# A change to a kernel

A Trainium2 kernel in raw Bass for eight cores. Each change is traced through the code before it is run; then its result is given, and at the end why.

## The inputs

From the reference program:

~~~python
kernel_name = 'mk_vit_tower_d2_tok_img768_r4_a6e4ff'
~~~

The reference program's inputs, by name, type and shape, before any split over the cores:

~~~text
x: float32 [32, 3, 96, 96]
L0_tok_W: float32 [192, 3, 16, 16]
L0_tok_b: float32 [192]
L0_attn_w_qkv: float32 [192, 576]
L0_attn_tab_vk: float32 [30, 16]
L0_attn_tab_hk: float32 [30, 16]
L0_attn_tab_vv: float32 [30, 16]
L0_attn_tab_hv: float32 [30, 16]
L0_attn_w_proj: float32 [192, 192]
L0_attn_b_proj: float32 [192]
L0_ffn_P: float32 [8, 192, 16]
L0_ffn_C: float32 [8, 64, 16]
L0_ffn_W1: float32 [8, 64, 16, 32]
L0_ffn_b1: float32 [8, 64, 32]
L0_ffn_W2: float32 [8, 64, 32, 16]
L0_ffn_b2: float32 [8, 64, 16]
L0_ffn_G1: float32 [128, 64]
L0_ffn_g1b: float32 [64]
L0_ffn_G2: float32 [64, 192]
L0_ffn_g2b: float32 [192]
L1_attn_norm_scale: float32 [192]
L1_attn_norm_bias: float32 [192]
L1_attn_W_attn: float32 [192, 576]
L1_attn_b_attn: float32 [576]
L1_attn_W_proj: float32 [192, 192]
L1_attn_b_proj: float32 [192]
L1_attn_sinks: float32 [12]
L1_attn_rezero: float32 [1]
L1_ffn_w_in: float32 [1024, 192]
L1_ffn_g_in: float32 [192]
L1_ffn_w_out: float32 [192, 512]
L1_ffn_g_out: float32 [512]
~~~

## The kernel

This version passes the check below. Parts that the changes do not touch are left out, as marked.

~~~python
import concourse.bass as bass
from concourse import mybir
from contextlib import ExitStack
F32, BF16 = mybir.dt.float32, mybir.dt.bfloat16
ACT, ALU, AX = mybir.ActivationFunctionType, mybir.AluOpType, mybir.AxisListType
CORES = 8
ALL_IMAGES, SIDE, PATCH = 32, 96, 16
IMAGES = ALL_IMAGES // CORES
GRID = SIDE // PATCH
TOK = GRID * GRID
NT = IMAGES * TOK
PER = 2
GROUPS = IMAGES // PER
GT = PER * TOK
E = 192
EC = E // 2
HEADS, HD = 12, 16
HP = 32
HG = HEADS // 4
QW = 64
NTW = (IMAGES - 1) * TOK + QW
PK = 3 * PATCH * PATCH // 128
ROWS, COLS = 7, 5
S_, R_, M_, H_, TOPK, G_ = 8, 16, 64, 32, 4, 64
# ... lines 25 to 28 left out
W1_COLS = M_ * H_ + S_ * M_ * H_ // (S_ * R_)
EBLK = M_ // 32
# ... lines 31 to 34 left out
W_PARTS, Z_PARTS = (0, 1, 0, 1, 0, 2), (0, 0, 1, 1, 2, 0)
PRODUCTS = len(W_PARTS)
BIAS_ROW = R_ * PRODUCTS
STACK = BIAS_ROW + 3
MAIN, QUAD = 128, 32
LEFT = NT - MAIN
HALVES = 2
HH = S_ // HALVES
VH = HH + 1
W1_CHUNKS = 4
W_CHUNKS, W_CHUNK, W_FROM, W_AT = 4, 512, 6, 10
def spread(ap, axis, n):
    ap = ap.unsqueeze(axis)
    shape = list(ap.shape)
    shape[axis] = n
# ... lines 50 to 55 left out
    return 2 * (j % 2) + j // 2
def position_classes(ap):
    v = images(ap)
# ... lines 59 to 64 stand in the diff
        self.nc, self.ps, self.banks, self.ident, self.src, self.xnT = nc, ps, banks, ident, src, xnT
        self.scale, self.bias = scale, bias
        self.stats, self.mean_var = sb(f"{tag}_stats", [GT, GROUPS, 6]), sb(f"{tag}_mean_var", [GT, GROUPS, 2])
        self.rstd, self.xn = sb(f"{tag}_rstd", [GT, GROUPS]), sb(f"{tag}_xn", [GT, GROUPS, E])
        self.steps, self.rooted, self.inverted, self.normed = (sem(f"{tag}_{n}") for n in
                                                               ("steps", "rooted", "inverted", "normed"))
        self.turned, self.copied = sem(f"{tag}_turned"), sem(f"{tag}_copied")
    def token_stats(self, dve, ready, p):
        dve.wait_ge(ready, p + 1)
        self.nc.vector.bn_stats(self.stats[:, p, :], self.src[:, p, :]).then_inc(self.steps, 1)
    def token_mean_var(self, dve, p):
        dve.wait_ge(self.steps, 2 * p + 1)
        self.nc.vector.bn_aggr(self.mean_var[:, p, :], self.stats[:, p, :]).then_inc(self.steps, 1)
    def normalise(self, dve, p):
# ... lines 79 to 81 left out
        self.nc.vector.tensor_scalar(self.xn[:, p, :], self.src[:, p, :], self.mean_var[:, p, 0:1],
                                     self.rstd[:, p:p + 1], ALU.subtract, ALU.mult).then_inc(self.normed, 1)
    def vector(self, dve, ready, make):
# ... lines 85 to 88 left out
        dve.wait_ge(self.steps, 2)
# ... lines 90 to 100 left out
    def scalar_roots(self, act):
        for p in range(GROUPS):
            act.wait_ge(self.steps, 2 * p + 2)
# ... lines 104 to 113 left out
    def scalar(self, act, p):
        act.wait_ge(self.turned, p + 1)
        turned = self.turned_rows(p)
        if self.scale is None:
            self.nc.scalar.copy(self.xnT[0:EC, :, group(p)], turned).then_inc(self.copied, 1)
# ... lines 119 to 129 left out
    def await_tokens(self, eng):
        eng.wait_ge(self.copied, GROUPS)
class Attention:
    BANK = (0, 4)
    def __init__(self, nc, tag, sem, sb, ps, ident, QT, KT, va, UT, start, sinks=None):
        self.nc, self.ps, self.ident, self.QT, self.KT, self.va, self.UT = nc, ps, ident, QT, KT, va, UT
# ... lines 136 to 141 left out
        self.steps, self.exp_ready = sem(f"{tag}_softmax_steps"), sem(f"{tag}_exp")
# ... lines 143 to 145 left out
        self.n = 0
    def gpsimd(self, pool):
        for p in range(GROUPS):
# ... lines 149 to 157 stand in the diff
                for j in range(4):
# ... lines 159 to 165 stand in the diff
        for n in range(HEADS // 2):
            pair = self.probs[p][:, n * 128:(n + 1) * 128]
            out = self.ps[:, self.BANK[p] + n // 4, n % 4 * 128:(n % 4 + 1) * 128]
            last = self.nc.tensor.transpose(out, pair, self.ident[:, :])
# ... lines 170 to 192 left out
    def shift(self, dve, p):
        nc, top = self.nc, self.top[:, p, :]
        dve.wait_ge(self.scored, p + 1)
        nc.vector.reduce_max(self.by_head(top), self.scores_of(p), AX.X).then_inc(self.steps, 1)
        self.n += 1
        dve.wait_ge(self.steps, self.n)
        if self.sinks is not None:
            nc.vector.tensor_tensor(top, top, self.sinks[:, :], ALU.max).then_inc(self.steps, 1)
            self.n += 1
            dve.wait_ge(self.steps, self.n)
# ... lines 203 to 216 left out
    def normalise(self, dve, p):
# ... lines 218 to 231 left out
        nc.vector.tensor_tensor(self.probs_of(p), self.probs_of(p), spread(self.by_head(den), 3, TOK),
                                ALU.mult).then_inc(self.probs_ready, 1)
    def copy_turned(self, eng, copy, p, half):
        eng.wait_ge(self.turned, 2 * p + half + 1)
        first, last = 4 * half, (4, HEADS // 2)[half]
        copy(self.pt[p][:, first:last, :].rearrange("k n q -> k (n q)"),
             self.ps[:, self.BANK[p] + half, 0:(last - first) * 128]).then_inc(self.turned_copied, 1)
    def copy_sums(self, eng, copy, p, half):
        eng.wait_ge(self.summed, p + 1)
        rows = slice(64 * half, 64 * (half + 1))
        copy(self.UT[rows, :, group(p)], self.ps[rows, self.BANK[p] + 2 + half, 0:HG * GT].rearrange(
            "f (g q) -> f g q", g=HG)).then_inc(self.sums_copied, 1)
    def vector(self, dve, values_copied, sums_alone=False):
        copy = self.nc.vector.tensor_copy
# ... lines 246 to 254 left out
    def scalar(self, act, copy_values, meanwhile=None, sums_alone=False):
        copy = self.nc.scalar.copy
# ... lines 257 to 268 left out
    def await_sums(self, eng, p):
        eng.wait_ge(self.sums_copied, 2 * p + 2)
def free_size(shape):
    n = 1
    for k in shape[1:]:
        n *= k
# ... lines 275 to 284 stand in the diff
    "w2": ("W2",),
    "ffn": ("gb_in", "gb_out", "w_in", "w_out"),
    "attention1": ("wq1", "wk1", "wv1", "rope_q", "rope_k", "fold", "mask1", "sinks", "norm_scale", "norm_bias", "wp1",
                   "bp1", "rezero"),
}
X_LOADS = [(0, 1), (1, 2), (2, 4), (4, PK)]
EARLY_PACKS = ("w1", "qkv0", "places0", "keys0", "sums0")
def program(nc, ins, shapes, ins_types, out):
    with ExitStack() as ctx:
        def sem(name):
            return ctx.enter_context(nc.semaphore(name))
        def allocator(stack):
            return lambda name, shape, dt=F32: stack.enter_context(nc.sbuf_tensor(name, shape, dt))
        sb, opening, closing = allocator(ctx), ExitStack(), ExitStack()
        early, late = allocator(opening), allocator(closing)
        ps = ctx.enter_context(nc.psum_tensor("banks", [128, 8, 512], F32))
        held, tiles, loaded = {}, {}, {}
        def hold(pack, sb):
            members = PACKS[pack]
            loaded[pack], tiles[pack] = sem(f"loaded_{pack}"), []
            for dt, tail in ((F32, "f"), (BF16, "b")):
                names = [n for n in members if ins_types[n] == dt]
                if names:
# ... lines 308 to 311 left out
                    for n in names:
                        shape, size = shapes[n], free_size(shapes[n])
# ... lines 314 to 320 left out
        def load(eng, pack):
            for tile, src in tiles[pack]:
                eng.dma_start(tile[:], src).then_inc(loaded[pack], 16)
        def await_pack(eng, pack):
            eng.wait_ge(loaded[pack], 16 * len(tiles[pack]))
        for pack in PACKS:
            if pack not in EARLY_PACKS:
                hold(pack, sb)
        ident = held["ident"]
# ... lines 330 to 337 left out
        sums_cleared, w_measured = sem("w_sums_cleared"), sem("w_measured")
        w_scaled, w_rounded = sem("w_scaled"), sem("w_rounded")
        zeros, zeros_ready = sb("zeros", [128, 512], BF16), sem("zeros_ready")
# ... lines 341 to 349 stand in the diff
        z_parts = [sb(f"z_part{n}", [128, NT], BF16) for n in range(3)]
        z_stack = sb("z_parts_by_row", [STACK, S_, NT], BF16)
        z_ones, z_done, z_ready = sem("z_bias_rows"), sem("z_product"), sem("z_ready")
# ... lines 353 to 357 left out
        best_ready, wanted_ready, e_centred = sem("best_ready"), sem("wanted_ready"), sem("expert_scores_centred")
        marked_ready, e_exp, weighed = sem("scores_marked_ready"), sem("expert_exp_ready"), sem("experts_weighed")
        best_centred, best_exp_ready = sem("best_centred"), sem("best_exp_ready")
        share_steps, e_shared = sem("share_steps"), sem("expert_exp_shared")
        w_cut = [sem(f"weight_parts_cut{h}") for h in range(HALVES)]
# ... lines 363 to 368 left out
        norm1 = LayerNorm(nc, "ln1", sem, sb, ps, (3, 4), ident, held["eps"][0:GT, 0:1], h1, xnT1)
        for pack in EARLY_PACKS:
            if pack != "w1":
                hold(pack, early)
        emb = early("x_and_tok_w", [128, PK, NT + E])
# ... lines 374 to 393 stand in the diff
        sc, marked = late("expert_scores", [128, HALVES, VH, W]), late("scores_marked", [128, HALVES, VH, W])
        best, wanted = late("best", [128, HALVES, VH, 8]), late("wanted", [128, HALVES, VH, 8])
        ex, best_exp = late("expert_exp", [128, HALVES, VH, M_]), late("best_exp", [128, HALVES, VH, TOPK])
        total = late("exp_total", [128, HALVES, VH])
        w_rest = late("weight_rest", [128, HALVES, VH * M_])
        w_parts = late("weight_parts", [128, HALVES, VH * EBLK, 3, 32], BF16)
# ... lines 400 to 403 left out
        norm2 = LayerNorm(nc, "ln2", sem, late, ps, (3, 4), ident, held["eps"][0:GT, 0:1], h2, xnT2[:, :, 0:NT], held["norm_scale"],
                          held["norm_bias"])
        attn1 = Attention(nc, "a1", sem, late, ps, ident, QT1, KT1, va1, UT1,
# ... lines 407 to 429 left out
        up_done, silu_ready, y_ready, y_squared = (sem("f_up_product"), sem("f_silu"), sem("f_y_ready"),
                                                   sem("f_y_squared"))
        y_steps, y_quantised, y_turned, y_copied = (sem("f_y_steps"), sem("f_y_quantised"), sem("f_y_turned"),
                                                    sem("f_y_copied"))
# ... lines 434 to 439 stand in the diff
            blk, j = divmod(rest, HH)
            return half, j, row + 8 * blk, row
# ... lines 442 to 451 left out
        def turned_parts(bank):
            return ps[0:96, bank, :].bitcast(BF16)[:, 0:VH * MAIN].rearrange("m (j t) -> m j t", t=MAIN)
# ... lines 454 to 458 left out
        def stay_warm(n, bank):
            for _ in range(n):
                nc.tensor.matmul(ps[:, bank, :], zeros[:, 0:128], zeros[:, :], start=True, stop=True)
# ... lines 462 to 473 left out
        def cut_weights(eng, ops, h):
            parts, left = w_parts[:, h, :, :, :], by_block(w_rest[:, h, :])
            eng.wait_ge(weighed, h + 1)
            ops.tensor_copy(parts[:, :, 0, :], weights_flat(h)).then_inc(w_cut[h], 1)
            eng.wait_ge(w_cut[h], 1)
            ops.tensor_tensor(left, weights_flat(h), parts[:, :, 0, :], ALU.subtract).then_inc(w_cut[h], 1)
            eng.wait_ge(w_cut[h], 2)
            ops.tensor_copy(parts[:, :, 1, :], left).then_inc(w_cut[h], 1)
            eng.wait_ge(w_cut[h], 3)
            ops.tensor_tensor(parts[:, :, 2, :], left, parts[:, :, 1, :], ALU.subtract).then_inc(w_cut[h], 1)
        def preload(function, column):
            nc.scalar.activation(act_junk[0:1, column:column + 1], zeros[0:1, 0:1], function)
# ... lines 486 to 518 stand in the diff
                for p in range(GROUPS):
# ... lines 520 to 526 stand in the diff
                stay_warm(5, 7)
                both = 2
                for k, p in ([(k, p) for k in range(both) for p in range(GROUPS)]
                             + [(k, p) for p in range(GROUPS) for k in range(both, PK)]):
                    for n, (lo, hi) in enumerate(X_LOADS):
                        if lo == k and p == 0:
                            pe.wait_ge(emb_loaded[n], 16)
                    last = nc.tensor.matmul(ps[0:GT, p, 0:E], emb[:, k, group(p)], emb[:, k, NT:NT + E],
# ... lines 535 to 544 stand in the diff
                for bank, w, done in ((4, "wq0", q0_done), (5, "wk0", k0_done)):
                    for g in range(HG):
                        for a in range(2):
                            last = nc.tensor.matmul(ps[0:held[w].shape[3], bank, g * NT:(g + 1) * NT], held[w][:, a, g, :],
                                                    xnT0[:, a, 0:NT], start=a == 0, stop=a == 1)
                    last.then_inc(done, 1)
                def values(xnT, w, done):
                    for b in range(IMAGES):
                        for odd in range(2):
                            for a in range(2):
                                last = nc.tensor.matmul(
                                    ps[QW * odd:QW * (odd + 1), VBANK, VCOL + b * EC:VCOL + (b + 1) * EC], xnT[:, a, b * TOK:b * TOK + QW],
                                    w[:, a, odd * EC:(odd + 1) * EC], start=a == 0, stop=a == 1)
                    last.then_inc(done, 1)
                def by_classes(matrices, src, bank, done):
                    out = head_columns(bank, matrices.shape[2])
                    for n, (cols, to) in enumerate(zip(position_classes(src), position_classes(out))):
                        last = nc.tensor.matmul(to, matrices[:, n, :], cols, start=n == 0, stop=n == CLASSES - 1,
# ... lines 563 to 576 stand in the diff
                    attn0.turn(pe, p)
                    stay_warm(2, attn0.sums_bank(p))
                    pe.wait_ge(v0_ready, 1)
                    attn0.weighted_sums(pe, p)
                    stay_warm((4, 2)[p], (0, 5)[p])
                await_pack(pe, "sums0")
                for p in range(GROUPS):
                    attn0.await_sums(pe, p)
# ... lines 585 to 594 left out
                await_pack(pe, "choice")
# ... lines 596 to 607 left out
                for h in range(HALVES):
                    nc.tensor.matmul(ps[:, SBANK[h], 0:HALF], zT[:, 0:MAIN], held["C"][:, h * HALF:(h + 1) * HALF],
                                     start=True, stop=True)
                    for j in range(HH):
                        last = nc.tensor.matmul(ps[QUAD * j:QUAD * (j + 1), SBANK[h], HALF:HALF + M_], zT[:, MAIN:MAIN + QUAD],
                                                held["C"][:, (HH * h + j) * M_:(HH * h + j + 1) * M_], start=True, stop=True)
# ... lines 614 to 634 stand in the diff
                    for odd in range(2):
                        for q in range(S_ // 2):
                            rows = slice(QUAD * q, QUAD * (q + 1))
                            last = nc.tensor.matmul(ps[0:BIAS_ROW, q, odd * NT:(odd + 1) * NT],
# ... lines 639 to 646 stand in the diff
                    if t >= 3:
                        pe.wait_ge(gelu_done, t - 2)
                    for u in triple(t):
# ... lines 650 to 681 left out
                def second(c4):
                    first_unit = 4 * c4
                    half = first_unit // HU
                    to = ps[:, 7, half * NT:(half + 1) * NT]
# ... lines 686 to 691 left out
                    for u in range(first_unit, first_unit + 4):
                        _, j, _, _ = unit(u)
                        last = nc.tensor.matmul(to[HP * j:HP * j + R_, :], held["W2"][:, u * R_:(u + 1) * R_],
                                                hidden[:, at_unit(u):at_unit(u) + NT], start=False,
                                                stop=u % HU >= HU - 4, skip_group_check=True)
                    last.then_inc(y_done, 1)
# ... lines 698 to 704 stand in the diff
                await_pack(pe, "experts")
                await_pack(pe, "w2")
                for i in range(SEXTETS):
# ... lines 708 to 732 left out
                await_pack(pe, "attention1")
# ... lines 734 to 742 left out
                nc.tensor.matmul(head_columns(4), held["fold"][:, :], k1_roped[:, :], start=True, stop=True).then_inc(
# ... lines 744 to 772 left out
                for p in range(GROUPS):
                    pe.wait_ge(x_copied, p + 1)
                    for n in (1, 0):
                        for a in range(2):
# ... lines 777 to 783 stand in the diff
                        last = nc.tensor.transpose(bank_bf16(128, 2 + p, 4 * GT)[:, a * GT:(a + 1) * GT],
                                                   yq[:, p, a * 128:(a + 1) * 128], held["identb"][0:GT, 0:GT])
                    last.then_inc(y_turned, 1)
                    pe.wait_ge(y_copied, p + 1)
                    for a in range(4):
                        last = nc.tensor.matmul(ps[0:GT, p, 0:E], yqT[p][:, a * GT:(a + 1) * GT], w_q[1][:, a, :],
                                                start=a == 0, stop=a == 3)
# ... lines 791 to 796 stand in the diff
                norm0.scalar_roots(act)
# ... lines 798 to 806 stand in the diff
                    nc.scalar.copy(va[:, :, :, 0:HD], ps[:, VBANK, VCOL:VCOL + IMAGES * EC].rearrange(
                        "k (b h d) -> k b h d", b=IMAGES, d=HD)).then_inc(ready, 1)
                def values0():
# ... lines 810 to 813 left out
                nc.scalar.copy(OT0[0:32, :, :].rearrange("f g t -> f (g t)"), head_columns(0)[0:32, :]).then_inc(o0_ready, 1)
                preload(ACT.Sqrt, 7)
                norm1.scalar_roots(act)
                for p in range(GROUPS):
# ... lines 818 to 828 stand in the diff
                    act.wait_ge(e_centred, h + 1)
                    nc.scalar.activation(ex[:, h, :, :], ex[:, h, :, :], ACT.Exp).then_inc(e_exp, 1)
                    if h == 0:
                        act.wait_ge(z_stacked, 1)
                        nc.scalar.copy(z_stack[0:BIAS_ROW, :, :].rearrange("k (q s) t -> k q (s t)", s=2),
                                       ps[0:BIAS_ROW, 0:S_ // 2, 0:2 * NT]).then_inc(z_copied, 1)
                preload(ACT.Gelu_apprx_tanh, 1)
                for t in range(TRIPLES):
# ... lines 837 to 842 left out
                    if t == W_FROM:
                        await_pack(act, "ffn")
                        act.wait_ge(sums_cleared, 2)
                    if t >= W_FROM and (t - W_FROM) % 2 == 0 and (t - W_FROM) // 2 < len(WEIGHT_CHUNKS):
                        k, c = WEIGHT_CHUNKS[(t - W_FROM) // 2]
                        flat = held[("w_in", "w_out")[k]].rearrange("p a n -> p (a n)")
                        cols = slice(c * W_CHUNK, min((c + 1) * W_CHUNK, flat.shape[1]))
                        nc.scalar.activation(w_q[k][:, :, :].rearrange("p a n -> p (a n)")[:, cols], flat[:, cols], ACT.Abs,
                                             accum_out=w_sums[0:flat.shape[0], k, c:c + 1]).then_inc(w_measured, 1)
# ... lines 852 to 855 left out
                await_pack(act, "attention1")
# ... lines 857 to 860 left out
                nc.scalar.copy(KT1[:, :], head_columns(4)).then_inc(k1_ready, 1)
# ... lines 862 to 869 left out
                def copy_x(p):
                    act.wait_ge(x_turned, p + 1)
                    nc.scalar.copy(xqT[p][:, :], bank_bf16(EC, 2 + p, 2 * GT)).then_inc(x_copied, 1)
# ... lines 873 to 877 left out
                def squares(p):
                    act.wait_ge(y_ready, p + 1)
# ... lines 880 to 890 left out
                                     scale=1.0 / FF).then_inc(y_rooted, 1)
                for p in range(GROUPS):
                    act.wait_ge(y_turned, p + 1)
# ... lines 894 to 899 stand in the diff
                def embedded(p):
                    dve.wait_ge(tok_done, p + 1)
# ... lines 902 to 913 stand in the diff
                    o0_ready, 1)
                dve.wait_ge(hb0_ready, 1)
                def attended(p):
                    dve.wait_ge(out0_done, p + 1)
                    nc.vector.tensor_tensor(h1[:, p, :], ps[0:GT, 1 + p, 0:E], hb0[:, p, :], ALU.add).then_inc(h1_ready, 1)
                norm1.vector(dve, h1_ready, attended)
                nc.vector.memset(sc[:, :, :, M_:W], SENTINEL).then_inc(sentinels, 1)
# ... lines 921 to 929 left out
                nc.vector.tensor_tensor(z_parts[2][:, :], z_rest[:, :], z_parts[1][:, :], ALU.subtract).then_inc(z_cut, 1)
                def find_best(h):
                    dve.wait_ge(e_copied, h + 1)
# ... lines 933 to 938 stand in the diff
                    nc.vector.tensor_copy(wanted[:, h, :, 0:TOPK], best[:, h, :, 0:TOPK]).then_inc(wanted_ready, 1)
                def mark(h):
                    dve.wait_ge(wanted_ready, h + 1)
                    for s in range(VH):
                        last = nc.vector.match_replace(marked[:, h, s, :], wanted[:, h, s, :], sc[:, h, s, :], 2 * TAKEN)
                    last.then_inc(marked_ready, 1)
                def shares(h):
                    dve.wait_ge(best_exp_ready, h + 1)
                    nc.vector.reduce_sum(total[:, h, :], best_exp[:, h, :, :], AX.X).then_inc(share_steps, 1)
                    dve.wait_ge(share_steps, 2 * h + 1)
                    nc.vector.reciprocal(total[:, h, :], total[:, h, :]).then_inc(share_steps, 1)
                def weigh(h):
                    dve.wait_ge(e_shared, h + 1)
                    dve.wait_ge(marked_ready, h + 1)
                    nc.vector.scalar_tensor_tensor(ex[:, h, :, :], marked[:, h, :, 0:M_], TAKEN, ex[:, h, :, :],
                                                   ALU.is_lt, ALU.mult).then_inc(weighed, 1)
                def copy_weights(h):
                    dve.wait_ge(g_turned, h + 1)
                    bank = pair_of_half(h)
                    to = g_stack[:, EBLK * HH * h:EBLK * HH * (h + 1), :]
                    for blk in range(EBLK):
                        parts, own = turned_parts(bank + blk), to[:, HH * blk:HH * (blk + 1), :]
                        nc.vector.tensor_copy(own[:, :, 0:MAIN], parts[:, 0:HH, :])
                        last = nc.vector.tensor_copy(own[:, :, MAIN:NT], parts[:, HH, :].rearrange(
                            "m (j t) -> m j t", t=QUAD)[:, :, 0:LEFT])
                    last.then_inc(g_copied, 1)
                    for q in range(HH // 2):
# ... lines 966 to 980 stand in the diff
                    units = sextet(i)
                    wide = (len(units) // 3 if len(units) > 3 else 1, min(len(units), 3) * NT)
# ... lines 983 to 992 left out
                    if i == W_AT + 2:
                        dve.wait_ge(w_scaled, 3)
                        nc.vector.reciprocal(w_inv[:, :], w_step[:, :]).then_inc(w_scaled, 1)
                        nc.vector.tensor_scalar(w_unit[:, :], w_step[:, :], 1.0 / 127.0, None, ALU.mult).then_inc(w_scaled, 1)
                    own = hidden[:, at_unit(6 * i):at_unit(6 * i) + len(units) * NT].rearrange("p (b n) -> p b n", b=wide[0])
                    nc.vector.tensor_tensor(own, own, ps[:, pair_of_sextet(i):pair_of_sextet(i) + wide[0], 0:wide[1]],
                                            ALU.mult).then_inc(mult_done, 1)
# ... lines 1000 to 1003 left out
                def expert_layer_added(p):
                    dve.wait_ge(g2_done, p + 1)
                    nc.vector.tensor_tensor(h2[:, p, :], ps[0:GT, 1 + p, 0:E], hb1[:, p, :], ALU.add).then_inc(
# ... lines 1007 to 1010 left out
                await_pack(dve, "attention1")
                dve.wait_ge(k1_done, 1)
                nc.vector.tensor_tensor(images(k1_roped[:, :]), images(head_columns(5)),
                                        spread(held["rope_k"][:, :], 1, HG * IMAGES), ALU.mult).then_inc(k1_parts, 1)
                dve.wait_ge(q1_done, 1)
                nc.vector.tensor_tensor(images(QT1[:, :]), images(head_columns(6)),
                                        spread(held["rope_q"][:, :], 1, HG * IMAGES), ALU.mult).then_inc(q1_ready, 1)
                def attended_again(p):
                    dve.wait_ge(hb2_ready, 1)
                    dve.wait_ge(out1_done, p + 1)
                    nc.vector.scalar_tensor_tensor(h3[:, p, :], ps[0:GT, 1 + p, 0:E], held["rezero"][0:GT, :], hb2[:, p, :],
                                                   ALU.mult, ALU.add).then_inc(h3_ready, 1)
# ... lines 1023 to 1093 left out
            def _(pool):
                nc.gpsimd.memset(xnT0[:, :, NT:NTW], 0.0).then_inc(pads0, 1)
# ... lines 1096 to 1098 left out
                def add_bias(dst, src, ready, bias, done):
                    pool.wait_ge(ready, GROUPS)
                    nc.gpsimd.tensor_tensor(dst[:, :, :], src[:, :, :], spread(bias, 1, GROUPS), ALU.add).then_inc(
                        done, 1)
                nc.gpsimd.memset(zT[:, NT:MAIN + QUAD], 0.0).then_inc(z_padded, 1)
                await_pack(pool, "w1")
                W1 = held["W1"]
# ... lines 1106 to 1109 left out
                await_pack(pool, "places0")
                nc.gpsimd.tensor_copy(va0[:, :, :, :].rearrange("k b h d -> k (b h) d"),
                                      spread(held["v_start0"], 1, IMAGES * HEADS // 2)).then_inc(va0_started, 1)
# ... lines 1113 to 1124 left out
                await_pack(pool, "sums0")
                add_bias(hb0, h0, h0_ready, held["bp0"][:, :], hb0_ready)
                def centre(h):
                    pool.wait_ge(e_copied, h + 1)
                    pool.wait_ge(best_ready, h + 1)
                    nc.gpsimd.tensor_tensor(ex[:, h, :, :], sc[:, h, :, 0:M_], spread(best[:, h, :, 0], 2, M_),
                                            ALU.subtract).then_inc(e_centred, 1)
                def share_out(h):
                    pool.wait_ge(e_exp, h + 1)
                    pool.wait_ge(share_steps, 2 * h + 2)
# ... lines 1135 to 1142 stand in the diff
                add_bias(hb1, h1, h1_ready, held["g2b"][:, :], hb1_ready)
                nc.gpsimd.memset(xnT2[:, :, :], 1.0).then_inc(pads1, 1)
                nc.gpsimd.memset(va1[:, :, :, :], 0.0).then_inc(pads1, 1)
                attn1.gpsimd(pool)
                await_pack(pool, "attention1")
                nc.gpsimd.tensor_scalar(scaled_bias[:, :], held["bp1"][:, :], held["rezero"][0:GT, :], None,
                                        ALU.mult).then_inc(scaled_bias_ready, 1)
                pool.wait_ge(w_scaled, 4)
                for k, w in enumerate((held["w_in"], held["w_out"])):
                    nc.gpsimd.tensor_scalar(w, w, w_inv[0:w.shape[0], k:k + 1], ROUND, ALU.mult, ALU.add).then_inc(
# ... lines 1153 to 1159 left out
                pool.wait_ge(y_ready, 1)
                nc.gpsimd.tensor_tensor(yg[:, 0, :], y[:, 0, :], held["gb_out"][0:GT, :], ALU.mult).then_inc(y0_gained, 1)
def laid_out(x, x_own, np, bf16):
# ... lines 1163 to 1174 left out
    def rows(w):
# ... lines 1176 to 1191 left out
    R0, C0, MAXREL = HD, HD + ROWS + 1, 14
# ... lines 1193 to 1197 left out
    def classes(tab_v, tab_h, value_side):
        m = z(CLASSES, 4, HP, 4, HP)
        def fill(n, tab, count, base, k):
            idx = [0 if k == count or j == count else min(max(j - k, -MAXREL), MAXREL) + MAXREL + 1
                   for j in range(count + 1)]
            for h in range(4):
                if value_side:
                    m[n, h, base:base + count + 1, h, :HD] = tab[idx]
                else:
                    m[n, h, :HD, h, base:base + count + 1] = tab[idx].T
        for k in range(ROWS):
            fill(k, tab_v, ROWS, R0, k)
        for k in range(COLS):
            fill(ROWS + k, tab_h, COLS, C0, k)
        fill(CLASSES - 1, tab_v, ROWS, R0, ROWS)
        fill(CLASSES - 1, tab_h, COLS, C0, COLS)
        for n in (*range(ROWS), CLASSES - 1):
            for h in range(4):
# ... lines 1216 to 1222 stand in the diff
        v0[:, t, R0 + (ROWS if t == 0 else (t - 1) // COLS)] = 1
        v0[:, t, C0 + (COLS if t == 0 else (t - 1) % COLS)] = 1
    out["v_start0"] = v0.reshape(128, HP)
    out["ident"] = np.eye(128, dtype=f)
    out["identb"] = np.eye(128, dtype=f).astype(bf16)
    out["P"] = rows(a["L0_ffn_P"].transpose(1, 0, 2).reshape(E, S_ * R_))
    C = z(S_, R_, S_, M_)
    b2 = z(2, M_, S_ // 2, 4, HP)
    for s in range(S_):
        C[s, :, s, :] = a["L0_ffn_C"][s].T
# ... lines 1233 to 1239 stand in the diff
    zsel = z(4, 2, R_, 2, 3, R_, PRODUCTS)
    for k, n in enumerate(Z_PARTS):
        for odd in range(2):
            zsel[:, odd, range(R_), odd, n, range(R_), k] = 1
# ... lines 1244 to 1291 left out
    for pack, names in PACKS.items():
# ... lines 1293 to 1313 left out
    for core in range(CORES):
# ... lines 1315 to 1325 left out
~~~

## The check

Each version is built for the chip and then run in the instruction-level simulator with its race detector on. The run must end, and the outputs must be finite and agree with the reference within bounds. A version can fail by a data race, a semaphore race, a deadlock, NaN or inf, wrong values, a read of memory that it has not written, or a refusal by the build. The simulator fills memory that was never written with NaN and refuses most reads of bytes that still belong to an earlier tile.

## Change 1, to the kernel above

~~~diff
--- before.py
+++ after.py
@@ -59,6 +59,7 @@
     grid = v[:, :, 1:TOK].rearrange("p b (r c) -> p b r c", c=COLS)
     return ([grid[:, :, r, :] for r in range(ROWS)] + [grid[:, :, :, c] for c in range(COLS)] + [v[:, :, 0:1]])
 CLASSES = ROWS + COLS + 1
+KEY_SLOTS = ROWS + 1
 class LayerNorm:
     def __init__(self, nc, tag, sem, sb, ps, banks, ident, eps, src, xnT, scale=None, bias=None):
         self.eps = eps
@@ -149,9 +150,10 @@
             self.nc.gpsimd.memset(self.probs[p][:, :].rearrange("q (h x) -> q h x", x=QW)[:, :, TOK:QW],
                                   0.0).then_inc(self.cleared, 1)
     def scores(self, pe, p):
-        for j in range(4):
-            self.nc.tensor.matmul(self.ps[:, self.BANK[p] + j, 0:HG * TOK], self.start[0], self.start[1], start=True,
-                                  stop=False, skip_group_check=True)
+        if self.start is not None:
+            for j in range(4):
+                self.nc.tensor.matmul(self.ps[:, self.BANK[p] + j, 0:HG * TOK], self.start[0], self.start[1], start=True,
+                                      stop=False, skip_group_check=True)
         for g in range(HG):
             for bb in range(PER):
                 at = g * NT + (p * PER + bb) * TOK
@@ -159,7 +161,7 @@
                     last = self.nc.tensor.matmul(
                         self.ps[QW * bb:QW * bb + TOK, self.BANK[p] + j, g * TOK:(g + 1) * TOK],
                         self.QT[HP * j:HP * (j + 1), at:at + TOK], self.KT[HP * j:HP * (j + 1), at:at + TOK],
-                        start=False, stop=True, skip_group_check=True)
+                        start=self.start is None, stop=True, skip_group_check=True)
         last.then_inc(self.scored, 1)
     def turn(self, pe, p):
         pe.wait_ge(self.probs_ready, p + 1)
@@ -275,10 +277,10 @@
     return n
 PACKS = {
     "first": ("tok_b", "ident", "eps"),
-    "w1": ("W1",),
     "qkv0": ("wq0", "wk0", "wv0"),
     "places0": ("kconst", "v_start0"),
     "keys0": ("key_classes",),
+    "w1": ("W1",),
     "sums0": ("value_classes", "wp0", "bp0"),
     "choice": ("P", "C", "identb", "zsel"),
     "experts": ("sel", "b2", "G1", "g1b", "G2", "g2b"),
@@ -341,9 +343,6 @@
         act_junk = sb("act_junk", [1, 9])
         w_stack = sb("w1_parts_by_row", [STACK, S_, M_ * H_], BF16)
         w1_cut, w1_stacked = sem("w1_cut"), sem("w1_parts_stacked")
-        w1_parts_out = [sem(f"w1_part{n}_out") for n in range(3)]
-        scratch_w1 = nc.dram_tensor("scratch_w1", (3, S_ * R_, M_ * H_), BF16, kind="Internal").ap()
-        scratch_b1 = nc.dram_tensor("scratch_b1", (3, 128, W1_COLS - M_ * H_), BF16, kind="Internal").ap()
         xnT1 = sb("xnT1", [EC, 2, NT])
         zT, z_rest = sb("zT", [128, MAIN + QUAD]), sb("z_rest", [128, NT])
         z_padded = sem("z_padded")
@@ -374,20 +373,21 @@
         emb_loaded = [sem(f"loaded_embedding{k}") for k in range(len(X_LOADS))]
         tok_done, h0_ready = sem("tok_done"), sem("h0_ready")
         xnT0 = early("xnT0", [EC, 2, NTW])
-        base, QT0, KT0 = early("q0_scaled", [HEADS // HG * HD, HG * NT]), early("QT0", [128, HG * NT]), early("KT0", [128, HG * NT])
+        base, QT0, KT0 = early("q0_scaled", [128, HG * NT]), early("QT0", [128, HG * NT]), early("KT0", [128, HG * NT])
         va0, va0_started = early("va0", [128, IMAGES, HEADS // 2, HP]), sem("va0_started")
         UT0, OT0 = early("UT0", [128, HG, NT]), early("OT0", [HEADS // HG * HD, HG, NT])
         pads0, pads1 = sem("pads0_cleared"), sem("pads1_cleared")
         q0_done, k0_done, v0_done = sem("q0_product"), sem("k0_product"), sem("v0_product")
         base_ready, k0_ready, v0_ready = sem("q0_scaled"), sem("k0_ready"), sem("v0_ready")
         q0_classed, q0_ready = sem("q0_classed"), sem("q0_ready")
+        q0_by_column, q0_halved = sem("q0_by_column"), sem("q0_halved")
         o0_classed, o0_ready, out0_done = sem("o0_classed"), sem("o0_ready"), sem("out0_product")
         h1_ready, h2_ready, h3_ready = sem("h1_ready"), sem("h2_ready"), sem("h3_ready")
         hold("w1", early)
         w1_parts = [early(f"w1_part{n}", [128, W1_COLS], BF16) for n in range(3)]
         norm0 = LayerNorm(nc, "ln0", sem, early, ps, (2, 3), ident, held["eps"][0:GT, 0:1], h0, xnT0[:, :, 0:NT])
         attn0 = Attention(nc, "a0", sem, early, ps, ident, QT0, KT0, va0, UT0,
-                          (zeros[:, 0:128], zeros[:, 0:HG * TOK]))
+                          None)
         opening.close()
         ctx.enter_context(closing)
         W = M_ + TOPK
@@ -434,6 +434,8 @@
         down_done, res_ready, stored = sem("f_down_product"), sem("result_ready"), sem("result_stored")
         def head_columns(bank, rows=128):
             return ps[0:rows, bank, 0:HG * NT]
+        def q_of_group(ap, p):
+            return ap.rearrange("f (g b t) -> f g b t", g=HG, t=TOK)[:, :, PER * p:PER * (p + 1), :]
         def unit(u):
             half, rest = divmod(u, HU)
             row, rest = divmod(rest, EBLK * HH)
@@ -486,33 +488,28 @@
         VBANK, VCOL = Attention.BANK[1] + 3, 512 - IMAGES * EC
         def bank_bf16(rows, bank, width):
             return ps[0:rows, bank, :].bitcast(BF16)[:, 0:width]
+        def load_x(eng, k):
+            lo, hi = X_LOADS[k]
+            eng.dma_start(emb[:, lo:hi, :], ins["emb"][:, lo:hi, :]).then_inc(emb_loaded[k], 16)
         with nc.Block() as block:
             @block.sync
             def _(sp):
-                for k, (lo, hi) in enumerate(X_LOADS):
-                    sp.dma_start(emb[:, lo:hi, :], ins["emb"][:, lo:hi, :]).then_inc(emb_loaded[k], 16)
-                for pack in PACKS:
-                    if pack not in ("experts", "w2", "ffn", "attention1"):
-                        load(sp, pack)
-                def part_out(n):
+                load_x(sp, 0)
+                load_x(sp, 2)
+                load(sp, "first")
+                for pack in ("places0", "keys0", "w1", "sums0", "choice"):
+                    load(sp, pack)
+                def part_stacked(n):
                     sp.wait_ge(w1_cut, (1, 3, 4)[n])
-                    sp.dma_start(scratch_w1[n], w1_parts[n][:, 0:M_ * H_]).then_inc(w1_parts_out[n], 16)
-                    sp.dma_start(scratch_b1[n], w1_parts[n][:, M_ * H_:W1_COLS]).then_inc(w1_parts_out[n], 16)
-                def part_stacked(n):
-                    sp.wait_ge(w1_parts_out[n], 2 * 16)
                     for k, part in enumerate(W_PARTS):
                         if part == n:
                             sp.dma_start(w_stack[k:BIAS_ROW:PRODUCTS, :, :],
-                                         scratch_w1[n].rearrange("(s r) n -> r s n", r=R_)).then_inc(w1_stacked, 16)
-                part_out(0)
+                                         w1_parts[n][:, 0:M_ * H_]).then_inc(w1_stacked, 16)
+                    sp.dma_start(w_stack[BIAS_ROW + n:BIAS_ROW + n + 1, :, :],
+                                 w1_parts[n][:, M_ * H_:W1_COLS]).then_inc(w1_stacked, 16)
+                for n in range(3):
+                    part_stacked(n)
                 load(sp, "experts")
-                part_stacked(0)
-                part_out(1)
-                part_stacked(1)
-                part_out(2)
-                part_stacked(2)
-                sp.dma_start(w_stack[BIAS_ROW:STACK, :, :].rearrange("n s c -> n (s c)"),
-                             scratch_b1.rearrange("n p c -> n (p c)")).then_inc(w1_stacked, 16)
                 load(sp, "w2")
                 load(sp, "ffn")
                 load(sp, "attention1")
@@ -520,7 +517,7 @@
                     sp.wait_ge(res_ready, p + 1)
                     sp.dma_start(out[group(p), :], res[:, p, :]).then_inc(stored, 16)
                 sp.wait_ge(stored, GROUPS * 16)
-                sp.wait_ge(w1_stacked, 16 * (PRODUCTS + 1))
+                sp.wait_ge(w1_stacked, 16 * (PRODUCTS + 3))
             @block.tensor
             def _(pe):
                 pe.wait_ge(zeros_ready, 1)
@@ -535,10 +532,17 @@
                                             start=k == 0, stop=k == PK - 1)
                     if k == PK - 1:
                         last.then_inc(tok_done, 1)
+                    elif p == GROUPS - 1 and k < both or p == 0 and k == 3:
+                        stay_warm(3, 7)
+                stay_warm(4, 7)
+                pe.wait_ge(h0_ready, 1)
+                stay_warm(4, 7)
+                pe.wait_ge(norm0.steps, 4)
+                stay_warm(4, 7)
                 await_pack(pe, "first")
-                stay_warm(6, 7)
                 for p in range(GROUPS):
                     norm0.tensor(pe, p)
+                stay_warm(2, 7)
                 await_pack(pe, "qkv0")
                 pe.wait_ge(pads0, 1)
                 norm0.await_tokens(pe)
@@ -563,14 +567,24 @@
                                                 skip_group_check=True)
                     last.then_inc(done, 1)
                 await_pack(pe, "keys0")
-                pe.wait_ge(base_ready, 1)
-                by_classes(held["key_classes"], base[:, :], 6, q0_classed)
-                stay_warm(3, 7)
+                pe.wait_ge(base_ready, 2)
+                cols, to = position_classes(base[:, :]), [position_classes(head_columns(bank)) for bank in (6, 7)]
+                sides = ([*range(ROWS), CLASSES - 1], [*range(ROWS, CLASSES)])
+                for i in range(KEY_SLOTS):
+                    for side, rows in enumerate((slice(0, 64), slice(64, 128))):
+                        if i < len(sides[side]):
+                            n = sides[side][i]
+                            last = nc.tensor.matmul(to[side][n], held["key_classes"][rows, i, :], cols[n][rows],
+                                                    start=i == 0, stop=i == len(sides[side]) - 1, skip_group_check=True)
+                            if i == len(sides[side]) - 1:
+                                last.then_inc((q0_classed, q0_by_column)[side], 1)
+                stay_warm(3, 2)
                 pe.wait_ge(k0_ready, 1)
+                pe.wait_ge(q0_ready, 1)
+                attn0.scores(pe, 0)
                 pe.wait_ge(q0_ready, 2)
-                attn0.scores(pe, 0)
+                attn0.scores(pe, 1)
                 values(xnT0, held["wv0"], v0_done)
-                attn0.scores(pe, 1)
                 pe.wait_ge(attn0.shifted, 1)
                 stay_warm(2, attn0.BANK[0] + 3)
                 for p in range(GROUPS):
@@ -614,21 +628,21 @@
                     last.then_inc(e_scored, 1)
                 def turn_weights(h):
                     bank = pair_of_half(h)
-                    pe.wait_ge(w_cut[h], 4)
-                    for blk in range(EBLK):
-                        def parts(s):
-                            return w_parts[:, h, EBLK * s + blk, :, :].rearrange("t k m -> t (k m)")
-                        to = turned_parts(bank + blk)
-                        for j in range(VH):
-                            nc.tensor.transpose(to[:, j, :], parts(j), held["identb"][:, :])
+                    pe.wait_ge(weighed, h + 1)
                     for q in range(HH // 2):
                         to = turned_weights(bank + q)
                         nc.tensor.transpose(to[:, 0:MAIN], ex[:, h, 2 * q:2 * q + 2, :].rearrange("t s m -> t (s m)"),
                                             ident[:, :])
                         for odd in range(2):
                             j = 2 * q + odd
-                            last = nc.tensor.matmul(to[M_ * odd:M_ * (odd + 1), MAIN:NT], ex[:, h, HH, :],
-                                                    ident[:, QUAD * j:QUAD * j + LEFT], start=True, stop=True)
+                            nc.tensor.matmul(to[M_ * odd:M_ * (odd + 1), MAIN:NT], ex[:, h, HH, :],
+                                             ident[:, QUAD * j:QUAD * j + LEFT], start=True, stop=True)
+                    pe.wait_ge(w_cut[h], 4)
+                    for blk in range(EBLK):
+                        to = turned_parts(bank + blk)
+                        for j in range(VH):
+                            parts = w_parts[:, h, EBLK * j + blk, :, :].rearrange("t k m -> t (k m)")
+                            last = nc.tensor.transpose(to[:, j, :], parts, held["identb"][:, :])
                     last.then_inc(g_turned, 1)
                 for n in range(3):
                     pe.wait_ge(z_cut, (1, 3, 4)[n])
@@ -639,8 +653,10 @@
                                                     held["zsel"][rows, odd, n, :], z_parts[n][rows, :],
                                                     start=n == 0 and odd == 0, stop=n == 2, skip_group_check=True)
                 last.then_inc(z_stacked, 1)
-                stay_warm(9, 4)
-                pe.wait_ge(w1_stacked, 16 * (PRODUCTS + 1))
+                stay_warm(4, 4)
+                pe.wait_ge(best_ready, 1)
+                stay_warm(4, 4)
+                pe.wait_ge(w1_stacked, 16 * (PRODUCTS + 3))
                 pe.wait_ge(z_ones, 1)
                 pe.wait_ge(z_copied, 1)
                 def first(t):
@@ -698,7 +714,10 @@
                 ahead, chunks = 5, 0
                 for t in range(3):
                     first(t)
-                stay_warm(10, 6)
+                pe.wait_ge(share_steps, 2)
+                stay_warm(5, 6)
+                pe.wait_ge(weighed, 1)
+                stay_warm(4, 6)
                 turn_weights(0)
                 for t in range(3, ahead):
                     first(t)
@@ -777,7 +796,11 @@
                             last = nc.tensor.matmul(ps[0:GT, 4 + 2 * p + n, :], xqT[p][:, a * GT:(a + 1) * GT],
                                                     w_q[0][:, a, n * FF:(n + 1) * FF], start=a == 0, stop=a == 1)
                         last.then_inc(up_done, 1)
-                stay_warm(20, 3)
+                stay_warm(12, 3)
+                pe.wait_ge(y_ready, 1)
+                stay_warm(8, 3)
+                pe.wait_ge(y_steps, 2)
+                stay_warm(4, 3)
                 for p in range(GROUPS):
                     pe.wait_ge(y_quantised, p + 1)
                     for a in range(4):
@@ -791,6 +814,9 @@
                     last.then_inc(down_done, 1)
             @block.scalar
             def _(act):
+                load_x(act, 1)
+                load_x(act, 3)
+                load(act, "qkv0")
                 act.wait_ge(zeros_ready, 1)
                 preload(ACT.Sqrt, 0)
                 await_pack(act, "first")
@@ -798,9 +824,10 @@
                 for p in range(GROUPS):
                     norm0.scalar(act, p)
                 act.wait_ge(q0_done, 1)
-                nc.scalar.mul(base[:, :], head_columns(4, HEADS // HG * HD), HD ** -0.5).then_inc(base_ready, 1)
-                act.wait_ge(q0_classed, 1)
-                nc.scalar.copy(QT0[0:64, :], ps[0:64, 6, 0:HG * NT]).then_inc(q0_ready, 1)
+                nc.scalar.mul(base[0:64, :], head_columns(4, HEADS // HG * HD), HD ** -0.5).then_inc(base_ready, 1)
+                act.wait_ge(q0_by_column, 1)
+                for p in range(GROUPS):
+                    nc.scalar.copy(q_of_group(QT0[:, :], p), q_of_group(head_columns(7), p)).then_inc(q0_halved, 1)
                 def copy_values(attn, va, done, ready):
                     act.wait_ge(done, 1)
                     act.wait_ge(attn.scored, 2)
@@ -818,11 +845,11 @@
                     norm1.scalar(act, p)
                 act.wait_ge(z_done, 1)
                 nc.scalar.copy(zT[:, 0:NT], ps[:, 5, 0:NT]).then_inc(z_ready, 1)
-                preload(ACT.Exp, 8)
                 for h in range(HALVES):
                     act.wait_ge(e_scored, h + 1)
                     nc.scalar.copy(sc[:, h, :, 0:M_], ps[:, SBANK[h], 0:VH * M_].rearrange(
                         "t (s m) -> t s m", s=VH)).then_inc(e_copied, 1)
+                preload(ACT.Exp, 8)
                 for h in range(HALVES):
                     act.wait_ge(best_centred, h + 1)
                     nc.scalar.activation(best_exp[:, h, :, :], best_exp[:, h, :, :], ACT.Exp).then_inc(best_exp_ready, 1)
@@ -894,6 +921,7 @@
                     nc.scalar.copy(yqT[p][:, :], bank_bf16(128, 2 + p, 4 * GT)).then_inc(y_copied, 1)
             @block.vector
             def _(dve):
+                nc.vector.memset(ps[:, :, 0:HG * TOK], 0.0)
                 nc.vector.memset(zeros[:, :], 0.0).then_inc(zeros_ready, 1)
                 nc.vector.memset(z_stack[BIAS_ROW:STACK, :, :], 1.0).then_inc(z_ones, 1)
                 await_pack(dve, "first")
@@ -902,12 +930,18 @@
                     nc.vector.tensor_tensor(h0[:, p, :], ps[0:GT, p, 0:E], held["tok_b"][:, :], ALU.add).then_inc(
                         h0_ready, 1)
                 norm0.vector_one_by_one(dve, h0_ready, embedded)
+                dve.wait_ge(q0_done, 1)
+                nc.vector.tensor_scalar(base[64:128, :], head_columns(4, HEADS // HG * HD), HD ** -0.5, None,
+                                        ALU.mult).then_inc(base_ready, 1)
                 await_pack(dve, "places0")
                 dve.wait_ge(k0_done, 1)
                 nc.vector.tensor_tensor(images(KT0[:, :]), images(head_columns(5)),
                                         spread(held["kconst"][:, :], 1, HG * IMAGES), ALU.add).then_inc(k0_ready, 1)
                 dve.wait_ge(q0_classed, 1)
-                nc.vector.tensor_copy(QT0[64:128, :], ps[64:128, 6, 0:HG * NT]).then_inc(q0_ready, 1)
+                for p in range(GROUPS):
+                    dve.wait_ge(q0_halved, p + 1)
+                    nc.vector.tensor_tensor(q_of_group(QT0[:, :], p), q_of_group(QT0[:, :], p),
+                                            q_of_group(head_columns(6), p), ALU.add).then_inc(q0_ready, 1)
                 attn0.vector(dve, v0_ready)
                 dve.wait_ge(o0_classed, 1)
                 nc.vector.tensor_copy(OT0[32:64, :, :].rearrange("f g t -> f (g t)"), head_columns(0)[32:64, :]).then_inc(
@@ -933,6 +967,7 @@
                     for s in range(VH):
                         last = nc.vector.max(best[:, h, s, :], sc[:, h, s, 0:M_])
                     last.then_inc(best_ready, 1)
+                def centre_best(h):
                     dve.wait_ge(best_ready, h + 1)
                     nc.vector.tensor_tensor(best_exp[:, h, :, :], best[:, h, :, 0:TOPK],
                                             spread(best[:, h, :, 0], 2, TOPK), ALU.subtract).then_inc(best_centred, 1)
@@ -966,15 +1001,17 @@
                         last = nc.vector.tensor_copy(wt[:, 2 * h + q, :], turned_weights(bank + q))
                     last.then_inc(wt_copied, 1)
                 find_best(0)
+                centre_best(0)
                 mark(0)
+                find_best(1)
                 shares(0)
-                find_best(1)
+                centre_best(1)
                 weigh(0)
                 cut_weights(dve, nc.vector, 0)
                 mark(1)
+                copy_weights(0)
                 shares(1)
                 weigh(1)
-                copy_weights(0)
                 for i in range(SEXTETS):
                     if i == ROUTE1:
                         copy_weights(1)
@@ -1135,8 +1172,8 @@
                     nc.gpsimd.tensor_tensor(ex[:, h, :, :], ex[:, h, :, :], spread(total[:, h, :], 2, M_),
                                             ALU.mult).then_inc(e_shared, 1)
                 centre(0)
+                centre(1)
                 share_out(0)
-                centre(1)
                 share_out(1)
                 cut_weights(pool, nc.gpsimd, 1)
                 await_pack(pool, "experts")
@@ -1216,7 +1253,12 @@
                 m[n, h, range(HD), h, range(HD)] = 1
         m = m[:, :, :, :, :HD] if value_side else m[:, :, :HD]
         return m.reshape(CLASSES, m.shape[1] * m.shape[2], -1).transpose(1, 0, 2)
-    out["key_classes"] = classes(a["L0_attn_tab_vk"], a["L0_attn_tab_hk"], False)
+    keys, halves = classes(a["L0_attn_tab_vk"], a["L0_attn_tab_hk"], False), z(2, 64, KEY_SLOTS, 4, HP)
+    halves[0, :, 0:ROWS] = keys[:, 0:ROWS].reshape(64, ROWS, 4, HP)
+    halves[1, :, 0:COLS] = keys[:, ROWS:ROWS + COLS].reshape(64, COLS, 4, HP)
+    halves[0, :, ROWS, :, :C0] = keys[:, CLASSES - 1].reshape(64, 4, HP)[:, :, :C0]
+    halves[1, :, COLS, :, C0:] = keys[:, CLASSES - 1].reshape(64, 4, HP)[:, :, C0:]
+    out["key_classes"] = halves.reshape(128, KEY_SLOTS, 128)
     out["value_classes"] = classes(a["L0_attn_tab_vv"], a["L0_attn_tab_hv"], True)
     v0 = z(2, QW, HP)
     for t in range(TOK):
@@ -1233,7 +1275,7 @@
         b2[s % 2, :, s // 2, s % 4, :R_] = a["L0_ffn_b2"][s]
     out["C"] = C.reshape(128, S_ * M_)
     out["b2"] = b2.reshape(128, S_ // 2, 128)
-    out["W1"] = np.concatenate([a["L0_ffn_W1"].transpose(0, 2, 1, 3).reshape(S_ * R_, M_ * H_),
+    out["W1"] = np.concatenate([a["L0_ffn_W1"].transpose(2, 0, 1, 3).reshape(R_ * S_, M_ * H_),
                                 a["L0_ffn_b1"].reshape(S_ * R_, -1)], axis=1)
     w2 = a["L0_ffn_W2"].reshape(HALVES, HH, EBLK, CH // EBLK, 128, R_)
     out["W2"] = w2.transpose(4, 0, 3, 2, 1, 5).reshape(128, -1)
~~~

### Trace

1. Hunks in order.
- `KEY_SLOTS` = 8.
- `scores`: no zeroing matmul when `start` is None; each product then uses `start=True`.
- `PACKS` reordered.
- DRAM scratch and `w1_parts_out` removed.
- `base` becomes 128 rows; `q0_by_column` and `q0_halved` are new; attn0 gets `None`.
- `q_of_group` and `load_x` are new.
- SP: loads split with ACT; W1 parts go SBUF to SBUF; the final count is `PRODUCTS + 3`.
- PE: warm matmuls move; key classes split over banks 6 and 7; `values` moves behind `scores(1)`; `turn_weights` is reordered.
- ACT: loads; `base[0:64]`; QT0 copied from bank 7; Exp preload moved.
- DVE: PSUM memset; `base[64:128]` from bank 4; QT0 add from bank 6; `centre_best` split off; order of the halves changed.
- Pool: `centre(1)` earlier.
- Host: key halves, W1 row order.

2. Scores. TOK=36, NT=144, HG=3, so 108 columns. Each (g, bb, j) product is one complete K=32 matmul into bank `BANK[p]+j`, partitions 0-35 or 64-99. Does `start=True` for g=1 destroy g=0? By the Trainium skill's PSUM page, the first flag clears bits, not data, and nothing accumulates later. Row tile j always has its own bank. Partitions 36-63 and 100-127 are no longer zeroed per call. They hold the initial `memset(ps[:, :, 0:HG * TOK], 0.0)` or older finite products, such as token rows 36-63 in banks 0 and 1. They are padding queries, and from such finite values their softmax is finite. The memset has no increment of its own, but the `zeros` memset behind it on the same FIFO engine increments `zeros_ready`, which PE and ACT await.

3. W1 path. `W_PARTS` holds three 0s, two 1s and one 2: 6 DMAs, plus 3 bias DMAs, is 9 = `PRODUCTS + 3`; both waits ask for 144. The destination [16, 8, 2048] walks r, s, n; source row p is now r*8+s, as `transpose(2, 0, 1, 3)` lays it out. Bias: [1, 8, 2048] against [128, 128], 16384 elements each. The dimensions differ, the counts agree, and no printed line refuses that.

4. `w1_parts` are now read until `w1_stacked`, and late tiles reuse early space. Which late writes precede that? Before `w1_parts`, the early packs and tiles plus `w1` take about 46 KB per partition. The printed late tiles `sc` to `w_parts` sum to 15240 bytes, so they lie below. Pool's later clears follow `cut_weights(pool, nc.gpsimd, 1)`, which needs `weighed` 2. `weigh(1)` now stands behind `copy_weights(0)`, which needs `g_turned` 1, which PE raises only after its `w1_stacked` wait. That orders them.

5. Key classes. Side 0 has slots 0-6 for rows and 7 for the class token (8 slots). Side 1 has five columns and the token (6 slots). Host halves match; the token is cut at C0=24, so the two sums add to the old matrix. Row groups 0-63 and 64-127 write different banks, 6 and 7. Each bank has one start, and each column is written once. ACT waits `q0_by_column` and reads bank 7; DVE waits `q0_classed` and `q0_halved` p+1 and reads bank 6. QT0 group p is complete at `q0_ready` p+1, the value awaited before `scores(p)`. Bank 7 is free at 2.

6. `base`. ACT: `act.wait_ge(q0_done, 1)` then `nc.scalar.mul(base[0:64, :], head_columns(4, HEADS // HG * HD), ...)`. DVE: `dve.wait_ge(q0_done, 1)` then `tensor_scalar(base[64:128, :], head_columns(4, HEADS // HG * HD), ...)`. Both sources are `ps[0:64, 4, 0:432]`: one bank, quadrants 0 and 1. PE waits `base_ready` 2, so the data is complete for it. Does anything order the two reads against each other? ACT has finished the norm0 copies, which precede `q0_done` through `await_tokens`. DVE's printed preceding work is the normalisation that feeds those copies. Neither waits on the other's increment; both leave on the same value. Each streams 432 columns, so the overlap is hundreds of nanoseconds. The Trainium skill's PSUM page counts ScalarE-read with VectorE-read on one bank and quadrant as a collision, with wrong reads as well as an error. This suspicion does not close.

7. How does the old code treat such pairs? The old QT0 copies read bank 6 at partitions 0-63 on ACT and 64-127 on DVE, disjoint quadrants. The OT0 copies split bank 0 at partition 32. `copy_turned` and `copy_sums` use a bank per half. So in these printed copies the engines never share a bank and quadrant; the new bank 4 pair does.

8. `values` after `scores(1)`. It writes bank 7, columns 128-511, while scores(1) occupy columns 0-107 there. DVE's read of p=1 after `scored` 2 could meet these PE writes. `attn0.vector(dve, v0_ready)` passes the completion of ACT's copy, which waits for `v0_done`; the lines placing that wait are left out. If it stands before the p=1 read, the pair is ordered; its position cannot be settled here. ACT's own read waits both `v0_done` and `scored` 2.

9. Deadlock in the expert part. DVE: best 0, centre 0, mark 0, best 1, shares 0 (ACT needs `best_centred` 1), centre 1, weigh 0. ACT needs `best_centred` 2 before the large exp of half 1; that precedes weigh 0. Pool `centre(1)` needs `best_ready` 2, which comes before shares 0. `copy_weights(0)` needs PE's first three triples, `z_copied`, `weighed` 1 and four cuts, all earlier. `shares(1)` uses `share_steps` 3 and 4. There is no cycle.

10. `turn_weights`: the fp32 transposes run first after `weighed`, the bf16 ones after `w_cut` 4. The transposes overwrite and the side matmuls are single products, so the order changes no sum; the final transpose signals `g_turned`. The remaining warm matmuls use bank 7 before its products, and bank 2 after `norm0.await_tokens`. SBUF: key classes go from 6656 to 4096 bytes; `base` keeps its row size.

11. Forecast: arithmetic, counts and lifetimes hold. The fault met first is ACT and DVE reading bank 4, partitions 0-63, together after `q0_done`, with no order between them and near-simultaneous starts. The second, only possible, is bank 7 in step 8. What remains uncertain is whether the detector reports a read against a read; the bank rule covers it, so a bank conflict is the likelier result.

Verdict before the run: it fails with a data race (chance of passing: 42 in 100).

### Result

The version failed with a data race.

~~~text
PsumBankConflict: PSUM bank conflict (core 0): Activation READ(banks) and the earlier DVE READ(banks) both use PSUM bank 4, partitions 0-31, and nothing orders them: the earlier instruction is DVE instruction #14 and engine Activation is only synchronized with DVE instructions through #13.
Prior Instruction I-1430 : DVE TensorScalarPtr wait:S[q0_product]>=1 out=[dt.float32@q0_scaled_set+27648:[[432, 64], [1, 432]]] in=[dt.float32@banks_set+2048:[[4096, 64], [1, 432]], 0.25] op0=AluOpType.mult reverse0=False op1=AluOpType.bypass reverse1=False apply_transpose=False is_tensor_scalar_addr=False is_scalar_tensor_tensor=False is_tensor_tensor_scan=False negate_second_output=False  update:S[q0_scaled]++1
Current Instruction I-1182 : ACT Activation wait:S[q0_product]>=1 out=[dt.float32@q0_scaled_set:[[432, 64], [1, 432]]] in=[dt.float32@banks_set+2048:[[4096, 64], [1, 432]], 0, 0.25, 0] func=ActivationFunctionType.Identity  update:S[q0_scaled]++1
~~~

## Trying a fix

Step 6 found this: DVE #14, the `base[64:128, :]` read, and ACT's `base[0:64, :]` read both wait only for `q0_product` 1 on bank 4; ACT is synchronized through DVE #13. DVE must wait for ACT's increment, `base_ready` 1.

~~~diff
--- before.py
+++ after.py
@@ -932,4 +932,5 @@
                 norm0.vector_one_by_one(dve, h0_ready, embedded)
                 dve.wait_ge(q0_done, 1)
+                dve.wait_ge(base_ready, 1)
                 nc.vector.tensor_scalar(base[64:128, :], head_columns(4, HEADS // HG * HD), HD ** -0.5, None,
                                         ALU.mult).then_inc(base_ready, 1)
~~~

Only ACT can raise `base_ready` to 1, since DVE's increment follows its own wait. The reads are therefore ordered, and PE's count of 2 stands. ACT's multiply needs nothing later from DVE, so no cycle arises. Bank 7 is likely ordered by the left-out wait for `v0_ready`. The remaining risk is a fault hidden behind this one, in the W1 transfers or reused SBUF, which the trace found sound from the printed lines. Chance of passing: 80 in 100.

The patched version passed the check.

The pass confirms the order: DVE's scaling now follows ACT's on bank 4, though this was not run on a chip. The patch cures the fault and gives up only the overlap of the two scalings. By the printed lines, an ACT wait for DVE's increment in its place, not in addition to it, would order the pair as well; that was not run. The forecast guessed at a left-out line for bank 7; the pass reports no conflict there but does not show which wait orders it. No run tested the other hunks alone.

## Why change 1 failed

The deciding rule is stated by the Trainium skill's PSUM page and applied by the check: two engines may not use one bank and 32-partition quadrant at once, reads against reads included. Before the change only ACT read bank 4 for `base`. A chip would be harmed if the reads overlap: the PSUM page measured a collision error and wrong data for ScalarE-read with VectorE-read (this kernel not run there).

The trace in hindsight. The forecast was right, and step 6 decided it. The result settles the doubt in step 11 whether the detector reports a read against a read: it does.

Step 10 is wrong that the remaining warm matmuls use only banks 7 and 2: the diff also splits or moves `stay_warm` calls on banks 4, 6 and 3, which the trace did not check; the failure does not turn on them. Step 8 rested on left-out lines of `attn0.vector`, and the failing run stopped before it could settle bank 7. The patched version keeps `values` after `scores(1)` and passed, so the check found no fault there. Step 4 also leaned on sizes of tiles partly left out.

To carry over. When work that one engine did on a PSUM tile is split between ScalarE and VectorE, check the source bank and 32-partition quadrants as well as the destinations: two reads released by the same semaphore value still conflict there unless another wait orders them.
